# A change to a kernel

A Trainium2 kernel in raw Bass. Each change is traced through the code before it is run; then its result is given, and at the end why.

## The inputs

From the reference program:

~~~python
kernel_name = 'mk_decoder_preln_d1_seqx_r2_042e71'
~~~

The reference program's inputs, by name, type and shape:

~~~text
x: float32 [2, 2048, 512]
ctx_1024: float32 [2, 77, 512]
mask_BxS2_bk0: bool [2, 77]
L0_attn_Wq: float32 [512, 512]
L0_attn_bq: float32 [512]
L0_attn_Wk: float32 [512, 512]
L0_attn_bk: float32 [512]
L0_attn_Wv: float32 [512, 512]
L0_attn_bv: float32 [512]
L0_xattn_Wq: float32 [512, 32]
L0_xattn_bq: float32 [32]
L0_xattn_Wk: float32 [512, 32]
L0_xattn_bk: float32 [32]
L0_xattn_Wv: float32 [512, 32]
L0_xattn_bv: float32 [32]
L0_xattn_Wout: float32 [512, 512]
L0_xattn_bout: float32 [512]
L0_ffn_Wg: float32 [8, 512]
L0_ffn_W1: float32 [8, 512, 2048]
L0_ffn_W2: float32 [8, 1024, 512]
~~~

## The kernel

This version passes the check below. Parts that the changes do not touch are left out, as marked.

~~~python
from contextlib import ExitStack
import concourse.bass as bass
from concourse import mybir
F32 = mybir.dt.float32
F32R = mybir.dt.float32r
BF16 = mybir.dt.bfloat16
U32 = mybir.dt.uint32
I32 = mybir.dt.int32
U8 = mybir.dt.uint8
ALU = mybir.AluOpType
ACT = mybir.ActivationFunctionType
AX = mybir.AxisListType
P = 128
D = 512
KC = D // P
NB, S = 2, 2048
N = NB * S
GT = 512
NG = S // GT
TI = GT // P
# ... lines 21 to 24 left out
CK, XH = 77, 32
PADW = 96
EX, TOPK, INNER = 8, 2, 1024
CAP = int(N * TOPK * 1.25 / EX)
ET = CAP // P
FJ = INNER // P
W1P, W2P = FJ, FJ // 2
# ... lines 32 to 43 stand in the diff
    table = nc.dram_tensor("slot_table", (TABLE, 2), U32, kind="Internal").ap()
    base = 16512
    front_at, ffn_at, keep_at = [0], [0], [0]
    def place(name, shape, dt, cursor):
        size = 2 if dt == BF16 else 1 if dt == U8 else 4
        for n in shape[1:]:
            size *= n
        t = nc.alloc_sbuf_tensor_at(name, list(shape), dt, offset=base + cursor[0])
        cursor[0] += (size + 31) // 32 * 32
        return t
    def keep(name, shape, dt=F32):
        return place(name, shape, dt, keep_at)
    ident = keep("ident", [P, P])
    tri = keep("tri", [P, P], BF16)
    onesb = keep("onesb", [P, P], BF16)
# ... lines 59 to 66 left out
    wqk = keep("wqk", [P, KC, NB * PADW])
    wgp = keep("wgp", [P, KC, PADW])
    sbias = keep("sbias", [P, NB, CK])
    maskf = keep("maskf", [P, NB, CK])
    kv = keep("kv", [P, PAIRS, PW])
    half_neg = keep("half_neg", [P, TI])
# ... lines 73 to 75 left out
    iota8i = keep("iota8i", [P, EX], I32)
    tok = keep("tok", [P, TI, TOPK])
    toki = keep("toki", [P, TI, TOPK], I32)
# ... lines 79 to 88 stand in the diff
    den = keep("den", [P, 2, 2, 4])
    zz = keep("zz", [P, 2, 2, 4])
    smax = keep("smax", [P, TI])
    ssum = keep("ssum", [P, TI])
    sinv = keep("sinv", [P, TI])
    lg = keep("lg", [P, TI, EX])
    top = keep("top", [P, TI, EX])
    topi = keep("topi", [P, TI, EX], U32)
    gd = keep("gd", [P, TI])
    ge = keep("ge", [P, TI])
# ... lines 99 to 102 left out
    hot = keep("hot", [P, TI, EX], BF16)
    pos = keep("pos", [P, TI, EX])
# ... lines 105 to 121 left out
    def fr(name, shape, dt=F32):
        return place(name, shape, dt, front_at)
    wq_hi, wq_lo, wk_hi, wk_lo = (fr(n, [P, KC, D], F32R) for n in ("wq_hi", "wq_lo", "wk_hi", "wk_lo"))
    x_in = fr("x_in", [P, TI, D])
    xn = fr("xn", [P, TI, D])
# ... lines 127 to 142 left out
    xr = [fr(f"xr{i}", [P, TI, D]) for i in range(2)]
    xn2 = xn
    xn3 = fr("xn3", [P, TI, D])
    vp = fr("vp", [CK, NB * D])
    sc = fr("sc", [P, TI, CK])
    sT_at = front_at[0]
    sT = fr("sT", [CK, TI * P])
# ... lines 150 to 155 left out
    xT2 = alias("xT2", [P, KC, GT], F32, k_at)
    xT3 = alias("xT3", [P, KC, GT], F32, k_at + 8192)
# ... lines 158 to 174 left out
    def ff(name, shape, dt=F32):
# ... lines 176 to 189 left out
    assert base + ffn_at[0] <= nc.sbuf_usable_end, ffn_at
    with ExitStack() as ctx:
        pg = ctx.enter_context(nc.psum_tensor("pg", [P, 4, 512], F32))
        pt = [ctx.enter_context(nc.psum_tensor(f"pt{i}", [P, 512], F32)) for i in range(2)]
        pj = [ctx.enter_context(nc.psum_tensor(f"pj{i}", [P, 512], F32)) for i in range(2)]
        def sem(name):
            return ctx.enter_context(nc.semaphore(name))
# ... lines 197 to 202 left out
        s_xset = sem("xattn_psum_ready")
        s_xev = sem("xattn_copied")
        s_vpev = sem("vp_copied")
# ... lines 206 to 212 stand in the diff
        s_t = sem("xT_psum_ready")
        s_thi = sem("xT_hi_ready")
        s_tlo = sem("xT_lo_ready")
# ... lines 216 to 231 left out
        s_oev = sem("attn_scaled")
        s_xn2 = sem("xn2_ready")
        s_bt = sem("B_transposes_ready")
        s_btev = sem("B_transposes_copied")
        s_s = sem("scores_psum_ready")
        s_sev = sem("scores_copied")
# ... lines 238 to 240 left out
        s_e = sem("score_exp_ready")
        s_x2p = sem("xattn_out_psum_ready")
        s_x2t = sem("x2_tile_ready")
        s_xn3 = sem("xn3_ready")
        s_lgp = sem("logits_psum_ready")
        s_lgev = sem("logits_copied")
        s_gd = sem("gate_diff_ready")
        s_ge = sem("gate_exp_ready")
        s_hot = sem("onehot_ready")
        s_pos = sem("positions_psum_ready")
        s_posev = sem("positions_copied")
        s_dest = sem("slots_ready")
        s_scat = sem("slots_written")
        s_st = sem("x2_x3_stored")
# ... lines 255 to 282 left out
        def wait_alone(engine, semaphore, value):
            engine.to_reg(value)
            engine.wait_ge(s_const, 2)
            engine.wait_ge(semaphore, value)
        @block.sync
        def _(sp):
            for dst, src in ((wk_raw[:], wk.rearrange("(k p) n -> p k n", p=P)),
                             (wq_raw[:], wq.rearrange("(k p) n -> p k n", p=P))):
                sp.dma_start(dst, src).then_inc(s_setup_in, 16)
            sp.dma_start(x_in[:], x_g[0, 0]).then_inc(s_xin, 16)
            for dst, src in ((wv_sb[:], wv.rearrange("(k p) n -> p k n", p=P)),
# ... lines 294 to 299 left out
                sp.dma_start(dst, src).then_inc(s_setup_in, 16)
            sp.wait_ge(s_const, 1)
            sp.dma_start(table_t, tabinit[:].bitcast(U32)).then_inc(s_init, 16)
            sp.dma_start(x3d[N:N + P, :], zrow[:]).then_inc(s_init, 16)
            sp.dma_start(out[N:N + P, :], zrow[:]).then_inc(s_init, 16)
            sp.wait_ge(s_vpev, NB)
            sp.wait_ge(s_xev, 3)
            sp.wait_ge(s_init, 48)
            with sp.Fori(0, NB) as b:
                x_b = batch_of(x_g, b)
                out_b, x3_b = batch_of(out_g, b), batch_of(x3_g, b)
                for g in range(1, NG):
                    sp.wait_ge(s_xn, b * NG + g)
                    sp.dma_start(x_in[:], x_b[g]).then_inc(s_xin, 16)
                for g in range(2):
                    sp.dma_start(xr[g][:], x_b[g]).then_inc(s_xr, 16)
                    wait_alone(sp, s_xr, b * 16 * NG + 16 * (g + 1))
                wait_alone(sp, s_xn, b * NG + NG)
                with sp.If(b < NB - 1):
                    sp.dma_start(x_in[:], x_g[NB - 1, 0]).then_inc(s_xin, 16)
# ... lines 320 to 326 stand in the diff
                        sp.dma_start(xr[g % 2][:], x_b[g + 2]).then_inc(s_xr, 16)
            def piece(e, s):
                if s < W1P:
                    return w1[e, s]
                return w2[e].rearrange("(q f p) n -> q p f n", q=W2P, p=P)[s - W1P]
            def dst(s):
                t = stage[s % STG]
                return t[:] if s < W1P else t[:].rearrange("p (f n) -> p f n", f=2)
            sp.wait_ge(s_kv, NB)
            for s in range(WP):
                if s == STG:
                    sp.wait_ge(s_meta, 1)
                    sp.dma_start(etab_next[:], table_t[:, 0:ET]).then_inc(s_etab, 16)
                if s >= STG:
                    sp.wait_ge(s_w_lo, s - STG + 1)
                sp.dma_start(dst(s), piece(0, s)).then_inc(s_wst[s % STG], 16)
            with sp.Fori(1, EX) as e:
                sp.wait_ge(s_etc, e)
                sp.dma_start(etab_next[:], table_t[:, bass.ds(e * ET, ET)]).then_inc(s_etab, 16)
                for s in range(WP):
                    sp.wait_ge(s_w_lo, e * WP + s - STG + 1)
                    if s < W1P:
                        src = w1[bass.ds(e, 1), s].rearrange("o p n -> (o p) n")
                    else:
                        src = w2[bass.ds(e, 1)].rearrange("o (q f p) n -> (o q) p f n",
                                                          q=W2P, p=P)[s - W1P]
                    sp.dma_start(dst(s), src).then_inc(s_wst[s % STG], 16)
            sp.wait_ge(s_etc, EX)
            sp.dma_start(etab_next[:], table_t[:, EX * ET:(EX + 1) * ET]).then_inc(s_etab, 16)
            tiles = sp.value_load(meta[0:1, 1, EX:EX + 1], min_val=0, max_val=EX * ET)
            wait_alone(sp, s_add, 16 * tiles)
        @block.gpsimd
        def _(pool):
# ... lines 360 to 371 left out
            step(p.memset(onesb[:], 1.0))
            step(p.affine_select(out=tri[:], in_=onesb[:], compare_op=ALU.is_gt, fill=0.0, base=0,
# ... lines 374 to 376 left out
            p.memset(wqk[:], 0.0)
            p.memset(wgp[:], 0.0)
            p.memset(half_neg[:], -0.5)
            p.memset(half_pos[:], 0.5)
            p.memset(minus1[:], -1.0)
            p.memset(carry[:], 0.0)
# ... lines 383 to 389 left out
            with pool.Fori(0, NB) as b:
                n[0] = 0
                def link(ins):
                    n[0] += 1
# ... lines 394 to 404 stand in the diff
                        if g == 0 and i == 0:
                            ins = p.tensor_copy(k_sum[:], kf[i % 2][:])
                        else:
                            wait_alone(pool, s_ks, b * NG * TI + g * TI + i)
                            ins = p.tensor_tensor(k_sum[:], k_sum[:], kf[i % 2][:], ALU.add)
                        ins.then_inc(s_ks, 1)
                def sigma(g):
                    wait_alone(pool, s_s2, b * NG + g + 1)
                    link(p.tensor_scalar(sig[:, :, 0], mv2[:, :, 1], CK / (CK - 1.0), None, ALU.mult))
                    link(p.tensor_tensor(sig[:, :, 1], sig[:, :, 0], half_pos[:], ALU.pow))
                    link(p.tensor_scalar(sig[:, :, 2], sig[:, :, 1], SIG_EPS, None, ALU.add))
                    p.tensor_tensor(sig[:, :, 3], sig[:, :, 2], minus1[:], ALU.pow).then_inc(s_sig, 1)
                def scatter(g):
                    wait_alone(pool, s_dest, b * NG + g + 1)
                    for c in range(TI * TOPK):
                        p.indirect_dma_start(
                            out=table, out_offset=bass.IndirectOffsetOnAxis(ap=dest[:, c:c + 1], axis=0),
                            in_=pack[:, c, :], in_offset=None).then_inc(s_scat, 16)
                rsqrt_var()
                for g in range(NG):
# ... lines 425 to 439 stand in the diff
                    p.indirect_dma_start(
                        out=xg[:, i, :], out_offset=None, in_=x3d,
                        in_offset=bass.IndirectOffsetOnAxis(ap=src_tab[:, t0 + i, 0:1], axis=0)
# ... lines 443 to 446 left out
            with pool.Fori(0, EX) as e:
                count = pool.value_load(meta[0:1, 0, bass.ds(e, 1)], min_val=0, max_val=CAP)
                tb = pool.value_load(meta[0:1, 1, bass.ds(e, 1)], min_val=0, max_val=EX * ET)
# ... lines 450 to 453 left out
                def ahead(c, tiles, from_next):
                    wait_alone(pool, s_xet, tb + 4 * c + CHUNKS[c])
                    if from_next:
                        wait_alone(pool, s_etab, 16 * (e + 2))
                        gather(etab_next, 0, tiles)
                    else:
                        gather(etab, 4 * (c + 1), tiles)
                def add_rows(c):
                    for i in range(CHUNKS[c]):
# ... lines 463 to 465 left out
                        p.indirect_dma_start(
                            out=out, out_offset=bass.IndirectOffsetOnAxis(ap=etab[:, t, 0:1], axis=0),
                            in_=ost[i % 2][:], in_offset=None, compute_op=ALU.add).then_inc(s_add, 16)
# ... lines 469 to 483 left out
        def _(act):
            a = nc.scalar
            act.wait_ge(s_setup_in, 16 * SETUP_LOADS)
            a.activation(wk_hi[:], wk_raw[:], ACT.Copy).then_inc(s_whi, 1)
            a.activation(wq_hi[:], wq_raw[:], ACT.Copy).then_inc(s_whi, 1)
            act.wait_ge(s_const, 2)
            a.activation(ones_r[:], ones[0:1, :], ACT.Copy)
            a.activation(bk_hi[:], bk_row[:], ACT.Copy).then_inc(s_whi, 1)
            for b in range(NB):
                act.wait_ge(s_xset, 3 + b)
                a.activation(vp[:, b * D:(b + 1) * D], pg[0:CK, b, :], ACT.Copy).then_inc(s_vpev, 1)
            with act.Fori(0, NB) as b:
                JG = 2 * TI
                def turned_hi(g):
                    for k in range(KC):
                        act.wait_ge(s_t, b * NG * KC + g * KC + k + 1)
                        a.activation(xT_hi[:, k, :], pt[k % 2][:], ACT.Copy).then_inc(s_thi, 1)
                def job(g, j):
# ... lines 502 to 505 left out
                    bias = 0.0 if j < TI else bq_c[:, j - TI:j - TI + 1]
                    a.activation(fe[j % 2][:], pj[j % 2][:], ACT.Exp, bias=bias)
                    a.activation(frl[j % 2][:], pj[j % 2][:], ACT.Relu, bias=bias).then_inc(s_feat, 1)
                def khi(g, i):
                    act.wait_ge(s_fm, b * NG * JG + g * JG + i + 1)
                    a.activation(k_hi[:, i, :], kf[i % 2][:], ACT.Copy).then_inc(s_khi, 1)
                for g in range(NG):
                    turned_hi(g)
                    act.wait_ge(s_xn, b * NG + g + 1)
                    if g:
                        act.wait_ge(s_g, b * NG + g)
                    a.activation(xn_hi[:], xn[:], ACT.Copy).then_inc(s_xnhi, 1)
# ... lines 518 to 521 left out
                act.wait_ge(s_g, (b + 1) * NG)
                for c in range(2):
                    a.activation(gT[:, c, :], pg[:, c, :], ACT.Copy)
# ... lines 525 to 552 stand in the diff
                        w2_hi[:, 2 * (s - W1P):2 * (s - W1P) + 2].rearrange("p f n -> p (f n)"))
            def split(e, s, final=None):
                act.wait_ge(s_wst[s % STG], e * (16 * WP // STG) + 16 * (s // STG + 1))
                if final is not None:
                    act.wait_ge(s_h, final * FJ + s + 1)
                a.activation(w_dst(s), stage[s % STG][:], ACT.Copy).then_inc(s_w_hi, 1)
            def evac_x(first, tiles):
                for i in tiles:
                    act.wait_ge(s_xet, first + i + 1)
                    a.activation(xe_hi[:, :, i * P:(i + 1) * P],
                                 pt[i % 2][:].rearrange("p (k t) -> p k t", k=KC), ACT.Copy).then_inc(s_xehi, 1)
# ... lines 564 to 566 left out
            with act.Fori(0, EX) as e:
                count = act.value_load(meta[0:1, 0, bass.ds(e, 1)], min_val=0, max_val=CAP)
                tb = act.value_load(meta[0:1, 1, bass.ds(e, 1)], min_val=0, max_val=EX * ET)
                ib = act.value_load(meta[0:1, 2, bass.ds(e, 1)], min_val=0, max_val=EX * 3)
                def jobs(c):
                    w = CHUNKS[c] * P
                    act.wait_ge(s_y, tb + 4 * c)
                    for j in range(FJ + 1):
                        if j < FJ:
# ... lines 576 to 578 left out
                            a.activation(gl[j % 2][:, 0:w], pg[:, j % 2, 0:w], ACT.Gelu).then_inc(s_gl, 1)
                        if j >= 1:
                            act.wait_ge(s_hp, (ib + c) * FJ + j)
                            a.activation(hg_hi[:, j - 1, 0:w], hp[(j - 1) % 2][:, 0:w],
                                         ACT.Copy).then_inc(s_hghi, 1)
                        if c == 0 and 2 <= j < 2 + W2P:
                            split(e, W1P + j - 2)
                def outs(c, last, ahead):
                    per = W1P // CHUNKS[c]
                    following = tb + 4 * c + CHUNKS[c]
                    for i in range(CHUNKS[c]):
# ... lines 590 to 602 left out
                        a.activation(ost[i % 2][:], pj[i % 2][:], ACT.Copy,
                                     scale=etab[:, t, 1:2].bitcast(F32)).then_inc(s_yev, 1)
# ... lines 605 to 617 left out
        def _(pe):
# ... lines 619 to 622 left out
            mm = nc.tensor.matmul
# ... lines 624 to 634 left out
            mm(pt[1][:, NB * CK:2 * NB * CK], bq_b[:], kT[:], start=True, stop=True).then_inc(s_xset, 1)
            for b in range(NB):
                for r in range(KC):
                    mm(pg[0:CK, b, :], vT[:, b * CK:(b + 1) * CK], wout_sb[:, r, :], start=r == 0, stop=False)
                mm(pg[0:CK, b, :], ones[0:1, 0:CK], bout_sb[:], start=False, stop=True).then_inc(s_xset, 1)
# ... lines 640 to 643 left out
            with pe.Fori(0, NB) as b:
                JG = 2 * TI
                def turn(g):
                    pe.wait_ge(s_xn, b * NG + g + 1)
# ... lines 648 to 675 left out
                def gram(g):
                    pe.wait_ge(s_xnlo, b * NG + g + 1)
                    for i in range(TI):
                        pe.wait_ge(s_klo, b * NG * TI + g * TI + i + 1)
                        for c in range(KC):
                            m = slice(c * P, (c + 1) * P)
                            ins = three(pg[:, c, :], xn_hi[:, i, m], xn_lo[:, i, m], k_hi[:, i, :], k_lo[:, i, :],
# ... lines 683 to 692 left out
                mm(pj[0][0:1, :], ones[:, 0:1], k_sum[:], start=True, stop=True).then_inc(s_krow, 1)
                pe.wait_ge(s_krev, b + 1)
                for m in range(KC):
                    mm(pj[1][:, m:m + 1], ksum_row[0:1, m * P:(m + 1) * P], ones[0:1, 0:1], start=True, stop=True)
                pe.wait_ge(s_gev, b + 1)
                for m in range(KC):
                    cols = slice(m * P, (m + 1) * P)
                    for c in range(KC):
                        mm(pt[0][:, cols], gT[:, c, cols], wv_sb[:, c, cols], start=c == 0, stop=False)
# ... lines 702 to 707 stand in the diff
                            pe.wait_ge(s_oev, n - 1)
                        for q in range(PAIRS):
                            ins = mm(pg[:, 2 * (i % 2) + q // 2, (q % 2) * PW:(q % 2 + 1) * PW],
# ... lines 711 to 788 stand in the diff
                for i in tiles:
                    if i >= 2:
                        pe.wait_ge(s_xelo, first + i - 1)
                    for k in range(KC):
                        ins = nc.tensor.transpose(pt[i % 2][:, k * P:(k + 1) * P], xg[:, i, k * P:(k + 1) * P], ident[:])
                    ins.then_inc(s_xet, 1)
            turn_rows(0, range(CHUNKS[0]), CHUNKS[0])
            with pe.Fori(0, EX) as e:
                count = pe.value_load(meta[0:1, 0, bass.ds(e, 1)], min_val=0, max_val=CAP)
                tb = pe.value_load(meta[0:1, 1, bass.ds(e, 1)], min_val=0, max_val=EX * ET)
                ib = pe.value_load(meta[0:1, 2, bass.ds(e, 1)], min_val=0, max_val=EX * 3)
                def up(c, tiles):
                    w = tiles * P
                    pe.wait_ge(s_xelo, tb + 4 * c + CHUNKS[c])
                    for j in range(FJ):
# ... lines 804 to 807 left out
                        for half in range(2):
                            m = slice(half * P, (half + 1) * P)
                            for k in range(KC):
                                ins = three(pg[:, 2 * half + j % 2, 0:w], w1_hi[:, j, k, m], w1_lo[:, j, k, m],
# ... lines 812 to 853 left out
        def _(dve):
# ... lines 855 to 870 left out
            v.tensor_scalar(vT[:], pj[1][:, 0:NB * CK], xbv_sb[:], None, ALU.add).then_inc(s_xev, 1)
# ... lines 872 to 875 left out
            for m in range(KC):
                v.tensor_copy(wqk[:, m, :].rearrange("p (b c) -> p b c", b=NB)[:, :, 0:CK],
                              pt[m // 3][:, m % 3 * NB * CK:(m % 3 + 1) * NB * CK]
                              .rearrange("p (b c) -> p b c", b=NB))
            v.tensor_copy(sbias[:], pt[1][:, NB * CK:2 * NB * CK].rearrange("p (b c) -> p b c", b=NB)
                          ).then_inc(s_xev, 1)
            v.tensor_scalar(maskf[:].rearrange("p b c -> p (b c)"), mask_sb[:], -1e-32, None, ALU.mult)
# ... lines 883 to 885 left out
            v.tensor_copy(wgp[:, :, 0:EX], wg_sb[:]).then_inc(s_xev, 1)
            dve.wait_ge(s_xev, 3)
            with dve.Fori(0, NB) as b:
                n[0] = 0
                ns = [0]
                JG = 2 * TI
                def link(ins, alone=False):
# ... lines 893 to 914 stand in the diff
                        dve.wait_ge(s_thi, b * NG * KC + g * KC + k + 1)
                        low(xT_lo[:, k, :], pt[k % 2][:], xT_hi[:, k, :]).then_inc(s_tlo, 1)
                def job(g, j):
                    m = b * NG * JG + g * JG + j
                    dve.wait_ge(s_feat, m + 1)
                    if j < TI:
# ... lines 921 to 923 left out
                        dst = kf[j % 2][:]
                    else:
                        dst = qT[:, j - TI, g * GT:(g + 1) * GT]
                    v.scalar_tensor_tensor(dst, fe[j % 2][:], 1.0, frl[j % 2][:], ALU.min, ALU.add
# ... lines 928 to 934 stand in the diff
                    low(xn_lo[:], xn[:], xn_hi[:]).then_inc(s_xnlo, 1)
                    for j in range(JG):
                        job(g, j)
# ... lines 938 to 941 left out
                        if g + 1 < NG:
                            if j == 0:
                                stats_in(g + 1, range(2))
                            if j == 1:
                                link(stats_in(g + 1, range(2, TI)))
# ... lines 947 to 953 stand in the diff
                ins.then_inc(s_gev, 1)
                dve.wait_ge(s_kv, b + 1)
                kvp = pt[0][:].rearrange("p (q c) -> p q c", q=PAIRS)
                v.tensor_copy(kv[0:HD, :, 0:HD], kvp[0:HD, :, 0:HD])
                v.tensor_copy(kv[HD:P, :, HW:HW + HD], kvp[HD:P, :, HD:P])
                v.tensor_copy(kv[0:HD, :, HD], pj[1][0:HD, 0:PAIRS])
                v.tensor_copy(kv[HD:P, :, HW + HD], pj[1][HD:P, 0:PAIRS]).then_inc(s_kvev, 1)
                def attention_out(g):
                    x1 = xr[g % 2]
                    dve.wait_ge(s_xr, 16 * (b * NG + g + 1))
                    for pair in range(TI // 2):
                        for q in range(2):
                            dve.wait_ge(s_o, b * NG * TI + g * TI + 2 * pair + q + 1)
                            ins = v.tensor_scalar(den[:, q], pg[:, 2 * q:2 * q + 2, HD:HD + 3 * HW + 1:HW],
                                                  Z_EPS, None, ALU.add)
                        link(ins)
                        for q in range(2):
                            ins = v.reciprocal(zz[:, q], den[:, q])
                        link(ins)
                        for q in range(2):
                            v.tensor_tensor(
                                fe[q][:].rearrange("p (a h c) -> p a h c", a=2, h=4),
                                pg[:, 2 * q:2 * q + 2, 0:4 * HW].rearrange("p a (h w) -> p a h w", w=HW)[:, :, :, 0:HD],
                                zz[:, q].unsqueeze(3).broadcast_to([P, 2, 4, HD]), ALU.mult).then_inc(s_oev, 1)
                        dve.wait_ge(s_oev, b * NG * TI + g * TI + 2 * pair + 2)
                        for q in range(2):
                            i = 2 * pair + q
# ... lines 981 to 993 stand in the diff
                        ins = v.bn_stats(st2[:, i, :], sc[:, i, :])
                    link(ins, True)
# ... lines 996 to 1001 stand in the diff
                                              ALU.subtract, ALU.mult)
                    link(ins)
                    link(v.tensor_tensor(sc[:], sc[:], maskf[:, bass.ds(b, 1), :].broadcast_to([P, TI, CK]), ALU.add))
                    link(v.tensor_reduce(smax[:], sc[:], AX.X, ALU.max))
                    v.tensor_tensor(sc[:], sc[:], smax[:].unsqueeze(2).broadcast_to([P, TI, CK]),
# ... lines 1007 to 1032 stand in the diff
                        ins = v.max(top[:, i, :], lg[:, i, :])
                    link(ins, True)
                    for i in range(TI):
                        ins = v.max_index(topi[:, i, :], top[:, i, :], lg[:, i, :])
                    v.tensor_tensor(gd[:], top[:, :, 1], top[:, :, 0], ALU.subtract).then_inc(s_gd, 1)
                    dve.wait_ge(s_gd, b * NG + g + 1)
                    link(v.tensor_copy(ef[:], topi[:, :, 0:TOPK]))
                    link(v.tensor_tensor(oh[:].rearrange("p i k e -> p (i k) e"),
# ... lines 1041 to 1055 stand in the diff
                    link(v.tensor_scalar(kept[:], pe_[:], float(CAP), None, ALU.is_lt))
                    link(v.tensor_tensor(slot[:], slot[:], trash[:], ALU.subtract))
                    link(v.tensor_tensor(slot[:], slot[:], kept[:], ALU.mult))
                    dve.wait_ge(s_scat, 16 * TI * TOPK * (b * NG + g))
                    v.tensor_tensor(dest[:], slot[:].rearrange("p i k -> p (i k)"),
                                    trash[:].rearrange("p i k -> p (i k)"), ALU.add)
                    v.tensor_copy(pack[:, :, 0], tok[:].rearrange("p i k -> p (i k)"))
                    v.tensor_copy(pack[:].bitcast(F32)[:, :, 1],
                                  gate[:].rearrange("p i k -> p (i k)")).then_inc(s_dest, 1)
# ... lines 1065 to 1080 stand in the diff
            n[0] = 0
            step(v.tensor_scalar(cnt[:], carry[0:1, :], float(CAP), None, ALU.min))
            v.tensor_copy(metaf[:, 0, 0:EX], cnt[:])
            v.tensor_scalar(more[:, 0, :], cnt[:], float(CHUNKS[0] * P), None, ALU.is_gt)
            step(v.tensor_scalar(more[:, 1, :], cnt[:], float((CHUNKS[0] + CHUNKS[1]) * P), None, ALU.is_gt))
            v.scalar_tensor_tensor(need_i[:], more[:, 0, :], 1.0, more[:, 1, :], ALU.add, ALU.add)
            step(v.tensor_scalar(need_t[:], more[:, 0, :], float(CHUNKS[1]), float(CHUNKS[0]), ALU.mult, ALU.add))
            step(v.scalar_tensor_tensor(need_t[:], more[:, 1, :], float(CHUNKS[2]), need_t[:], ALU.mult, ALU.add))
            v.tensor_tensor_scan(metaf[:, 1, 1:EX + 1], need_t[:], zero8[:], 0.0, ALU.add, ALU.add)
            step(v.tensor_tensor_scan(metaf[:, 2, 1:EX + 1], need_i[:], zero8[:], 0.0, ALU.add, ALU.add))
# ... lines 1091 to 1101 left out
            def evac_x(first, tiles):
# ... lines 1103 to 1109 left out
            with dve.Fori(0, EX) as e:
# ... lines 1111 to 1113 left out
                def jobs(c):
                    w = CHUNKS[c] * P
                    for j in range(FJ + 1):
                        if j < FJ:
                            dve.wait_ge(s_gl, (ib + c) * FJ + j + 1)
                            dve.wait_ge(s_hglo, (ib + c) * FJ + max(j - 1, 0))
                            v.tensor_tensor(hp[j % 2][:, 0:w], gl[j % 2][:, 0:w], pg[:, 2 + j % 2, 0:w],
                                            ALU.mult).then_inc(s_hp, 1)
# ... lines 1122 to 1175 left out
~~~

## The check

Each version is built for the chip and then run in the instruction-level simulator with its race detector on. The run must end, and the outputs must be finite and agree with the reference within bounds. A version can fail by a data race, a semaphore race, a deadlock, NaN or inf, wrong values, a read of memory that it has not written, or a refusal by the build. The simulator fills memory that was never written with NaN and refuses most reads of bytes that still belong to an earlier tile.

## Change 1, to the kernel above

~~~diff
--- before.py
+++ after.py
@@ -32,12 +32,13 @@
 WP = W1P + W2P
 STG = 4
 CHUNKS = [4, 4, 2]
+POS = TI * PADW
 SLOTS = EX * CAP
 PHANTOM = CAP
 TRASH = SLOTS + PHANTOM
 TABLE = TRASH + N * TOPK
 LN_EPS, Z_EPS, SIG_EPS = 1e-5, 1e-6, 1e-8
-DVE_B, POOL_B = 112, 24
+DVE_B, POOL_B = 112, 32
 def decoder(nc, x, wq, wk, wv, bq, bk, bv, ctxT, xwqT, xbq, xwk, xbk, xwv4, xbv4, wout, bout,
             mask, wg, w1, w2, out):
     x3d = nc.dram_tensor("x3_rows", (N + P, D), F32, kind="Internal").ap()
@@ -79,10 +80,9 @@
     trash = keep("trash", [P, TI, TOPK])
     trashi = keep("trashi", [P, TI, TOPK], I32)
     carry = keep("carry", [P, EX])
-    st = keep("st", [P, TI, 6])
-    mv = keep("mv", [P, TI, 2])
-    rstd = keep("rstd", [P, TI])
-    var_e = keep("var_e", [P, TI])
+    st, mv = ([keep(f"{n}{q}", [P, TI, w]) for q in range(2)] for n, w in (("st", 6), ("mv", 2)))
+    var_e, rstd, neg_mean, shift = ([keep(f"{n}{q}", [P, TI]) for q in range(2)]
+                                    for n in ("var_e", "rstd", "neg_mean", "shift"))
     st2 = keep("st2", [P, TI, 6])
     mv2 = keep("mv2", [P, TI, 2])
     sig = keep("sig", [P, TI, 4])
@@ -206,7 +206,9 @@
         s_init = sem("dram_initialised")
         s_xin = sem("x_in_loaded")
         s_stat = sem("stats_ready")
+        s_stat2 = sem("second_stats_ready")
         s_rstd = sem("rstd_ready")
+        s_rstd2 = sem("second_rstd_ready")
         s_xn = sem("xn_ready")
         s_xnhi = sem("xn_hi_ready")
         s_xnlo = sem("xn_lo_ready")
@@ -320,7 +322,7 @@
                 for g in range(NG):
                     sp.wait_ge(s_x2t, (b * NG + g + 1) * TI)
                     sp.dma_start(out_b[g], xr[g % 2][:]).then_inc(s_st, 16)
-                    sp.wait_ge(s_xn3, b * NG + g + 1)
+                    sp.wait_ge(s_xn3, (b * NG + g + 1) * TI)
                     sp.dma_start(x3_b[g], xn3[:]).then_inc(s_st, 16)
                     wait_alone(sp, s_st, b * 32 * NG + 32 * (g + 1))
                     if g + 2 < NG:
@@ -394,11 +396,27 @@
                     ins.then_inc(s_pool, 1)
                     wait_alone(pool, s_pool, b * POOL_B + n[0])
                 ns = [0]
+                def inverse_std(q):
+                    link(p.tensor_scalar(var_e[q][:], mv[q][:, :, 1], LN_EPS, None, ALU.add))
+                    return p.tensor_tensor(rstd[q][:], var_e[q][:], half_neg[:], ALU.pow)
+                def shift_of(q):
+                    return p.tensor_tensor(shift[q][:], neg_mean[q][:], rstd[q][:], ALU.mult)
                 def rsqrt_var():
                     ns[0] += 1
-                    wait_alone(pool, s_stat, b * 3 * NG + ns[0])
-                    link(p.tensor_scalar(var_e[:], mv[:, :, 1], LN_EPS, None, ALU.add))
-                    p.tensor_tensor(rstd[:], var_e[:], half_neg[:], ALU.pow).then_inc(s_rstd, 1)
+                    wait_alone(pool, s_stat, b * 2 * NG + ns[0])
+                    inverse_std(0).then_inc(s_rstd, 1)
+                def norm2():
+                    ns[0] += 1
+                    wait_alone(pool, s_stat, b * 2 * NG + ns[0])
+                    p.tensor_scalar(neg_mean[0][:], mv[0][:, :, 0], -1.0, None, ALU.mult)
+                    link(inverse_std(0))
+                    shift_of(0).then_inc(s_rstd, 1)
+                def norm3(g):
+                    wait_alone(pool, s_stat2, b * NG + g + 1)
+                    wait_alone(pool, s_xn3, (b * NG + g) * TI)
+                    p.tensor_scalar(neg_mean[1][:], mv[1][:, :, 0], -1.0, None, ALU.mult)
+                    link(inverse_std(1))
+                    shift_of(1).then_inc(s_rstd2, 1)
                 def k_sums(g):
                     for i in range(TI):
                         wait_alone(pool, s_fm, b * NG * 2 * TI + g * 2 * TI + i + 1)
@@ -425,15 +443,15 @@
                     k_sums(g)
                     if g + 1 < NG:
                         rsqrt_var()
-                for g in range(NG + 1):
+                for g in range(NG + 2):
                     if g < NG:
-                        rsqrt_var()
-                    if g >= 1:
-                        rsqrt_var()
+                        norm2()
+                    if 1 <= g <= NG:
+                        norm3(g - 1)
                     if g < NG:
                         sigma(g)
-                    if g >= 1:
-                        scatter(g - 1)
+                    if g >= 2:
+                        scatter(g - 2)
                 assert n[0] == POOL_B, n[0]
             def gather(src_tab, t0, tiles):
                 for i in range(tiles):
@@ -525,28 +543,36 @@
                 act.wait_ge(s_krow, b + 1)
                 a.activation(ksum_row[:], pj[0][0:1, :], ACT.Copy).then_inc(s_krev, 1)
                 nt = [0]
+                BT = (2 * TI + 1) * NG
                 def turned(dst):
-                    for k in range(KC):
-                        nt[0] += 1
-                        act.wait_ge(s_bt, b * (2 * KC + 1) * NG + nt[0])
-                        a.activation(dst[:, k, :], pt[0][:], ACT.Copy).then_inc(s_btev, 1)
-                for g in range(NG + 1):
+                    bank = pt[nt[0] % 2]
+                    nt[0] += 1
+                    act.wait_ge(s_bt, b * BT + nt[0])
+                    a.activation(dst, bank[0:dst.shape[0]].rearrange("p (k t) -> p k t", t=P) if len(dst.shape) == 3
+                                 else bank[0:dst.shape[0], :], ACT.Copy).then_inc(s_btev, 1)
+                def normalise(dst, src, q, done, dstT):
+                    for i in range(TI + 1):
+                        if i < TI:
+                            a.activation(dst[:, i, :], src[:, i, :], ACT.Identity, bias=shift[q][:, i:i + 1],
+                                         scale=rstd[q][:, i:i + 1]).then_inc(done, 1)
+                        if i >= 1:
+                            turned(dstT[:, :, (i - 1) * P:i * P])
+                for g in range(NG + 2):
                     if g < NG:
-                        act.wait_ge(s_xn2, b * NG + g + 1)
-                        turned(xT2)
-                    if g >= 1:
-                        turned(xT3)
+                        act.wait_ge(s_rstd, b * 2 * NG + NG + g + 1)
+                        normalise(xn2, xr[g % 2], 0, s_xn2, xT2)
+                    if 1 <= g <= NG:
+                        act.wait_ge(s_rstd2, b * NG + g)
+                        act.wait_ge(s_st, 32 * (b * NG + g - 1))
+                        normalise(xn3, xr[(g - 1) % 2], 1, s_xn3, xT3)
+                    if g >= 2:
+                        act.wait_ge(s_gd, b * NG + g - 1)
+                        a.activation(ge[:], gd[:], ACT.Exp).then_inc(s_ge, 1)
                     if g < NG:
                         act.wait_ge(s_ex, b * NG + g + 1)
                         a.activation(sc[:], sc[:], ACT.Exp).then_inc(s_e, 1)
-                    if g >= 1:
-                        act.wait_ge(s_gd, b * NG + g)
-                        a.activation(ge[:], gd[:], ACT.Exp).then_inc(s_ge, 1)
-                    if g < NG:
-                        nt[0] += 1
-                        act.wait_ge(s_bt, b * (2 * KC + 1) * NG + nt[0])
-                        a.activation(sT[:], pt[0][0:CK, :], ACT.Copy).then_inc(s_btev, 1)
-                assert nt[0] == (2 * KC + 1) * NG
+                        turned(sT[:])
+                assert nt[0] == BT
             act.wait_ge(s_meta, 1)
             def w_dst(s):
                 return (w1_hi[:, s].rearrange("p k n -> p (k n)") if s < W1P else
@@ -702,6 +728,8 @@
                     ins = mm(pt[0][:, cols], ksum_row[0:1, cols], bv_row[0:1, cols], start=False, stop=True)
                 ins.then_inc(s_kv, 1)
                 def attend(g, tiles):
+                    if g >= 2 and tiles[0] == 0:
+                        pe.wait_ge(s_x2t, (b * NG + g - 1) * TI)
                     for i in tiles:
                         n = b * NG * TI + g * TI + i
                         if g or i >= 2:
@@ -711,78 +739,78 @@
                                      qT[:, q, g * GT + i * P:g * GT + (i + 1) * P], kv[:, q, :], start=True, stop=True)
                         ins.then_inc(s_o, 1)
                 nt = [0]
-                BT = (2 * KC + 1) * NG
-                def bank_free():
-                    if nt[0]:
-                        pe.wait_ge(s_btev, b * BT + nt[0])
+                BT = (2 * TI + 1) * NG
+                def bank():
+                    if nt[0] >= 2:
+                        pe.wait_ge(s_btev, b * BT + nt[0] - 1)
                     nt[0] += 1
-                def turn_b(src):
-                    for k in range(KC):
-                        bank_free()
-                        for i in range(TI):
-                            ins = nc.tensor.transpose(pt[0][:, i * P:(i + 1) * P], src[:, i, k * P:(k + 1) * P],
-                                                      ident[:])
-                        ins.then_inc(s_bt, 1)
+                    return pt[(nt[0] - 1) % 2]
+                def turn_and_multiply(src, done, turned, g, out, w, ready):
+                    for i in range(TI + 1):
+                        if i < TI:
+                            pe.wait_ge(done, (b * NG + g) * TI + i + 1)
+                            to = bank()
+                            for k in range(KC):
+                                ins = nc.tensor.transpose(to[:, k * P:(k + 1) * P], src[:, i, k * P:(k + 1) * P],
+                                                          ident[:])
+                            ins.then_inc(s_bt, 1)
+                        if i >= 1:
+                            pe.wait_ge(s_btev, b * BT + nt[0] - (1 if i < TI else 0))
+                            for k in range(KC):
+                                ins = mm(out[:, (i - 1) * PADW:i * PADW], turned[:, k, (i - 1) * P:i * P], w(k),
+                                         start=k == 0, stop=k == KC - 1)
+                    ins.then_inc(ready, 1)
                 def scores(g):
-                    pe.wait_ge(s_xn2, b * NG + g + 1)
-                    turn_b(xn2)
+                    if g:
+                        pe.wait_ge(s_sev, b * NG + g)
+                    turn_and_multiply(xn2, s_xn2, xT2, g, pj[0],
+                                      lambda k: wqk[:, k, bass.ds(b * PADW, PADW)], s_s)
+                def logits(g):
+                    if g:
+                        pe.wait_ge(s_lgev, b * NG + g)
+                    turn_and_multiply(xn3, s_xn3, xT3, g, pj[1], lambda k: wgp[:, k, :], s_lgp)
+                def turn_exp(g):
+                    pe.wait_ge(s_e, b * NG + g + 1)
+                    to = bank()
+                    for i in range(TI):
+                        ins = nc.tensor.transpose(to[0:CK, i * P:(i + 1) * P], sc[:, i, :], ident[:])
+                    ins.then_inc(s_bt, 1)
+                def values(g):
                     pe.wait_ge(s_btev, b * BT + nt[0])
+                    pe.wait_ge(s_oev, (b * NG + min(g + 2, NG)) * TI)
                     for i in range(TI):
-                        for k in range(KC):
-                            ins = mm(pj[0][:, i * PADW:(i + 1) * PADW], xT2[:, k, i * P:(i + 1) * P],
-                                     wqk[:, k, bass.ds(b * PADW, PADW)], start=k == 0, stop=k == KC - 1)
-                    ins.then_inc(s_s, 1)
-                def values(g):
-                    pe.wait_ge(s_e, b * NG + g + 1)
-                    bank_free()
-                    for i in range(TI):
-                        ins = nc.tensor.transpose(pt[0][0:CK, i * P:(i + 1) * P], sc[:, i, :], ident[:])
-                    ins.then_inc(s_bt, 1)
-                    pe.wait_ge(s_btev, b * BT + nt[0])
-                    for i in range(TI):
-                        if i >= 2:
-                            pe.wait_ge(s_x2t, b * NG * TI + g * TI + i - 1)
-                        bank = pj[1] if i % 2 == 0 else pt[1]
-                        mm(bank[:], sT[:, i * P:(i + 1) * P], vp[:, bass.ds(b * D, D)],
+                        mm(pg[:, i, :], sT[:, i * P:(i + 1) * P], vp[:, bass.ds(b * D, D)],
                            start=True, stop=True).then_inc(s_x2p, 1)
-                def logits(g):
-                    pe.wait_ge(s_xn3, b * NG + g + 1)
-                    turn_b(xn3)
-                    pe.wait_ge(s_btev, b * BT + nt[0])
-                    if g + 1 < NG:
-                        pe.wait_ge(s_sev, b * NG + g + 2)
-                    for i in range(TI):
-                        for k in range(KC):
-                            ins = mm(pj[0][:, i * PADW:(i + 1) * PADW], xT3[:, k, i * P:(i + 1) * P], wgp[:, k, :],
-                                     start=k == 0, stop=k == KC - 1)
-                    ins.then_inc(s_lgp, 1)
                 def positions(g):
                     pe.wait_ge(s_hot, b * NG + g + 1)
-                    bank = pj[0]
+                    if g:
+                        pe.wait_ge(s_posev, b * NG + g)
                     for i in range(TI):
                         for q in range(i + 1):
-                            mm(bank[:, i * EX:(i + 1) * EX], (tri if q == i else onesb)[:], hot[:, q, :],
+                            mm(pj[0][:, POS + i * EX:POS + (i + 1) * EX], (tri if q == i else onesb)[:], hot[:, q, :],
                                start=q == 0, stop=q == i)
                     for q in range(TI):
-                        ins = mm(bank[:, TI * EX:(TI + 1) * EX], onesb[:], hot[:, q, :], start=q == 0, stop=q == TI - 1)
+                        ins = mm(pj[0][:, POS + TI * EX:POS + (TI + 1) * EX], onesb[:], hot[:, q, :],
+                                 start=q == 0, stop=q == TI - 1)
                     ins.then_inc(s_pos, 1)
                 pe.wait_ge(s_kvev, b + 1)
                 attend(0, range(TI))
-                for g in range(NG + 1):
+                for g in range(NG + 2):
+                    if 1 <= g <= NG:
+                        values(g - 1)
                     if g < NG:
                         scores(g)
-                    if g >= 1:
+                    if 1 <= g <= NG:
                         logits(g - 1)
+                    if g >= 2:
+                        positions(g - 2)
                     if g + 1 < NG:
                         attend(g + 1, range(2))
-                    if g >= 1:
-                        positions(g - 1)
+                    if g < NG:
+                        turn_exp(g)
                     if g + 1 < NG:
                         attend(g + 1, range(2, TI))
-                    if g < NG:
-                        values(g)
-                    if g >= 1:
-                        pe.wait_ge(s_posev, b * NG + g)
+                assert nt[0] == BT
             pe.wait_ge(s_meta, 1)
             def turn_rows(first, tiles, total):
                 pe.wait_ge(s_xg, 16 * (first + total))
@@ -893,22 +921,21 @@
                     n[0] += 1
                     ins.then_inc(s_dve, 1)
                     (wait_alone if alone else wait)(dve, s_dve, b * DVE_B + n[0])
-                def aggregate():
+                def aggregate(q=0):
                     for i in range(TI):
-                        ins = v.bn_aggr(mv[:, i, :], st[:, i, :])
-                    ins.then_inc(s_stat, 1)
-                    ns[0] += 1
-                def normalise(dst, src):
-                    dve.wait_ge(s_rstd, b * 3 * NG + ns[0])
+                        ins = v.bn_aggr(mv[q][:, i, :], st[q][:, i, :])
+                    ins.then_inc(s_stat2 if q else s_stat, 1)
+                def normalise(g):
+                    dve.wait_ge(s_rstd, b * 2 * NG + g + 1)
                     for i in range(TI):
-                        ins = v.tensor_scalar(dst[:, i, :], src[:, i, :], mv[:, i, 0:1], rstd[:, i:i + 1],
+                        ins = v.tensor_scalar(xn[:, i, :], x_in[:, i, :], mv[0][:, i, 0:1], rstd[0][:, i:i + 1],
                                               ALU.subtract, ALU.mult)
-                    return ins
+                    ins.then_inc(s_xn, 1)
                 def stats_in(g, tiles):
                     if tiles[0] == 0:
                         dve.wait_ge(s_xin, 16 * (b * NG + g + 1))
                     for i in tiles:
-                        ins = v.bn_stats(st[:, i, :], x_in[:, i, :])
+                        ins = v.bn_stats(st[0][:, i, :], x_in[:, i, :])
                     return ins
                 def turned_lo(g):
                     for k in range(KC):
@@ -928,7 +955,7 @@
                                            ).then_inc(s_fm, 1)
                 link(stats_in(0, range(TI)), True)
                 aggregate()
-                normalise(xn, x_in).then_inc(s_xn, 1)
+                normalise(0)
                 for g in range(NG):
                     turned_lo(g)
                     dve.wait_ge(s_xnhi, b * NG + g + 1)
@@ -947,7 +974,7 @@
                             if j == 2:
                                 aggregate()
                             if j == 5:
-                                normalise(xn, x_in).then_inc(s_xn, 1)
+                                normalise(g + 1)
                 dve.wait_ge(s_g, (b + 1) * NG)
                 for c in range(2, KC):
                     ins = v.tensor_copy(gT[:, c, :], pg[:, c, :])
@@ -981,13 +1008,12 @@
                             ins = v.tensor_tensor(x1[:, i, :], x1[:, i, :], fe[q][:], ALU.add)
                         link(ins)
                         for q in range(2):
-                            ins = v.bn_stats(st[:, 2 * pair + q, :], x1[:, 2 * pair + q, :])
+                            ins = v.bn_stats(st[0][:, 2 * pair + q, :], x1[:, 2 * pair + q, :])
                     link(ins, True)
                     aggregate()
-                    normalise(xn2, x1).then_inc(s_xn2, 1)
-                def softmax(g):
+                def score_stats(g):
                     dve.wait_ge(s_s, b * NG + g + 1)
-                    v.tensor_tensor(sc[:], pj[0][:, 0:TI * PADW].rearrange("p (i c) -> p i c", c=PADW)[:, :, 0:CK],
+                    v.tensor_tensor(sc[:], pj[0][:, 0:POS].rearrange("p (i c) -> p i c", c=PADW)[:, :, 0:CK],
                                     sbias[:, bass.ds(b, 1), :].broadcast_to([P, TI, CK]), ALU.add).then_inc(s_sev, 1)
                     dve.wait_ge(s_sev, b * NG + g + 1)
                     for i in range(TI):
@@ -996,6 +1022,7 @@
                     for i in range(TI):
                         ins = v.bn_aggr(mv2[:, i, :], st2[:, i, :])
                     ins.then_inc(s_s2, 1)
+                def softmax(g):
                     dve.wait_ge(s_sig, b * NG + g + 1)
                     for i in range(TI):
                         ins = v.tensor_scalar(sc[:, i, :], sc[:, i, :], mv2[:, i, 0:1], sig[:, i, 3:4],
@@ -1007,26 +1034,24 @@
                                     ALU.subtract).then_inc(s_ex, 1)
                 def cross_out(g):
                     x2 = xr[g % 2]
-                    dve.wait_ge(s_e, b * NG + g + 1)
-                    link(v.tensor_reduce(ssum[:], sc[:], AX.X, ALU.add))
-                    link(v.reciprocal(sinv[:], ssum[:]))
                     for i in range(TI + 1):
                         m = b * NG * TI + g * TI + i
                         if i < TI:
                             dve.wait_ge(s_x2p, m + 1)
-                            bank = pj[1] if i % 2 == 0 else pt[1]
-                            v.scalar_tensor_tensor(x2[:, i, :], bank[:], sinv[:, i:i + 1], x2[:, i, :],
+                            v.scalar_tensor_tensor(x2[:, i, :], pg[:, i, :], sinv[:, i:i + 1], x2[:, i, :],
                                                    ALU.mult, ALU.add).then_inc(s_x2t, 1)
                         if i >= 1:
                             dve.wait_ge(s_x2t, m)
-                            ins = v.bn_stats(st[:, i - 1, :], x2[:, i - 1, :])
+                            ins = v.bn_stats(st[1][:, i - 1, :], x2[:, i - 1, :])
                     link(ins, True)
-                    aggregate()
-                    dve.wait_ge(s_st, 32 * (b * NG + g))
-                    normalise(xn3, x2).then_inc(s_xn3, 1)
+                    aggregate(1)
+                def sums(g):
+                    dve.wait_ge(s_e, b * NG + g + 1)
+                    link(v.tensor_reduce(ssum[:], sc[:], AX.X, ALU.add))
+                    link(v.reciprocal(sinv[:], ssum[:]))
                 def route(g):
                     dve.wait_ge(s_lgp, b * NG + g + 1)
-                    v.tensor_copy(lg[:], pj[0][:, 0:TI * PADW].rearrange("p (i c) -> p i c", c=PADW)[:, :, 0:EX]
+                    v.tensor_copy(lg[:], pj[1][:, 0:TI * PADW].rearrange("p (i c) -> p i c", c=PADW)[:, :, 0:EX]
                                   ).then_inc(s_lgev, 1)
                     wait_alone(dve, s_lgev, b * NG + g + 1)
                     for i in range(TI):
@@ -1041,15 +1066,16 @@
                                          ef[:].rearrange("p i k -> p (i k)").unsqueeze(2).broadcast_to([P, TI * TOPK, EX]),
                                          iota8[:].unsqueeze(1).broadcast_to([P, TI * TOPK, EX]), ALU.is_equal))
                     v.tensor_tensor(hot[:], oh[:, :, 0, :], oh[:, :, 1, :], ALU.add).then_inc(s_hot, 1)
+                def gates(g):
                     dve.wait_ge(s_ge, b * NG + g + 1)
                     link(v.tensor_scalar(gs[:], ge[:], 1.0, None, ALU.add))
                     link(v.reciprocal(gate[:, :, 0], gs[:]))
                     link(v.tensor_tensor(gate[:, :, 1], ge[:], gate[:, :, 0], ALU.mult))
                 def place_tokens(g):
                     dve.wait_ge(s_pos, b * NG + g + 1)
-                    link(v.tensor_tensor(pos[:], pj[0][:, 0:TI * EX].rearrange("p (i e) -> p i e", e=EX),
+                    link(v.tensor_tensor(pos[:], pj[0][:, POS:POS + TI * EX].rearrange("p (i e) -> p i e", e=EX),
                                          carry[:].unsqueeze(1).broadcast_to([P, TI, EX]), ALU.add))
-                    v.tensor_tensor(carry[:], pj[0][:, TI * EX:(TI + 1) * EX], carry[:], ALU.add).then_inc(s_posev, 1)
+                    v.tensor_tensor(carry[:], pj[0][:, POS + TI * EX:POS + (TI + 1) * EX], carry[:], ALU.add).then_inc(s_posev, 1)
                     link(v.tensor_tensor(ohp[:], oh[:], pos[:].unsqueeze(2).broadcast_to([P, TI, TOPK, EX]), ALU.mult))
                     link(v.tensor_reduce(pe_[:], ohp[:], AX.X, ALU.add))
                     v.scalar_tensor_tensor(slot[:], ef[:], float(CAP), pe_[:], ALU.mult, ALU.add)
@@ -1065,16 +1091,21 @@
                     dve.wait_ge(s_dest, b * NG + g + 1)
                     v.tensor_scalar(tok[:], tok[:], float(GT), None, ALU.add)
                     link(v.tensor_scalar(trash[:], trash[:], float(GT * TOPK), None, ALU.add))
-                for g in range(NG + 1):
+                for g in range(NG + 2):
                     if g < NG:
                         attention_out(g)
-                    if g >= 1:
+                    if 1 <= g <= NG:
                         cross_out(g - 1)
+                    if g >= 2:
+                        route(g - 2)
+                    if g < NG:
+                        score_stats(g)
+                    if g >= 2:
+                        gates(g - 2)
+                        place_tokens(g - 2)
                     if g < NG:
                         softmax(g)
-                    if g >= 1:
-                        route(g - 1)
-                        place_tokens(g - 1)
+                        sums(g)
                 assert n[0] == DVE_B, n[0]
             dve.wait_ge(s_scat, 16 * TI * TOPK * NB * NG)
             dve.wait_ge(s_st, 32 * NB * NG)
~~~

### Trace

1. Hunks in order.
- Constants: `POS` = 4·96 = 384; `POOL_B` 24 → 32.
- `st`, `mv`, `var_e`, `rstd` become pairs; new pairs `neg_mean`, `shift`; new `s_stat2`, `s_rstd2`.
- SP: `s_xn3` is counted per tile.
- Pool: `norm2`, `norm3`; loop of NG+2 trips; `scatter(g-2)`.
- ACT: takes over normalisation into `xn2`/`xn3`; `turned` alternates `pt[0]`/`pt[1]`; BT = 9·4 = 36.
- PE: `attend` waits on `s_x2t`; scores into `pj[0]`, logits into `pj[1]`, values into `pg[:, i]`, positions into `pj[0][:, 384:424]`; new order.
- DVE: `aggregate(q)`, `score_stats`, `sums`, `gates`; new order.

2. Counts. Pool links per batch: `rsqrt_var` 4·1, `norm2` 4·2, `norm3` 4·2, `sigma` 4·3 = 32, equal to `POOL_B`. The old code had 12·1 + 12 = 24. DVE links only move, so 112 stands. `s_stat` and `s_rstd` rise 4 + 4 = 2·NG per batch, matching `b * 2 * NG`. `bank()` on PE and `turned` on ACT are each called 4 + 4 + 1 per group = 36 times. The sequence per trip is scores, logits, `turn_exp` on PE and xn2, xn3, `turned(sT)` on ACT, so the bank parities agree.

3. Orders with b = 0.
PE: attend(0); trip 0: scores0, attend1a, turn_exp0, attend1b; trip 1: values0, scores1, logits0, attend2a, turn_exp1, attend2b; trip 2: values1, scores2, logits1, positions0, attend3a, turn_exp2, attend3b; trip 3: values2, scores3, logits2, positions1, turn_exp3; trip 4: values3, logits3, positions2; trip 5: positions3.
DVE trip 2: attention_out2, cross_out1, route0, score_stats2, gates0, place_tokens0, softmax2, sums2.

4. Deadlock? Trip 0: attention_out0 → `norm2` → ACT normalise → scores0 → score_stats0 → `sigma` → softmax0 → exp → turn_exp0 and sums0; a straight chain. attend1a waits `s_oev` ≥ 3, 4, given in attention_out0. attend1b needs 5, 6 from attention_out1 pair 0, which needs `s_o` ≥ 6 from attend1a: met. values0 needs `s_oev` ≥ 8, which needs attend1b, already issued. attend2a waits `s_x2t` ≥ 4 from cross_out0, which needs values0 only. Trip 2: attention_out2 needs `s_xr` ≥ 48; SP reloads `xr[0]` after `s_xn3` ≥ 4 (ACT trip 1) and `s_st` ≥ 32: met. logits1 waits `s_lgev` ≥ 1; route0 follows cross_out1, which needs values1, issued earlier. ACT trip 2 waits `s_gd` ≥ 1 (route0) before `s_ex` ≥ 3; gates0 waits `s_ge` ≥ 1 before softmax2; the order fits. positions0 needs `s_hot` ≥ 1 from route0. Trips 4 and 5: values3 needs `s_oev` ≥ 16, route3 needs logits3, `scatter(3)` needs place_tokens3. No cycle appears.

5. `pg`. values(g) writes banks 0–3 after `s_oev` ≥ (g+2)·4, the last reader of attend(g+1). attend(g+2) overwrites after `s_x2t` ≥ (g+1)·4, all four reads of cross_out(g). For g = 2, 3: values3 overwrites what cross_out2 read. Is that ordered? values3 follows logits2, which waits `s_xn3` ← `s_rstd2` ← `s_stat2` ← cross_out2's `aggregate(1)`; the chain closes it.

6. `pj[1]`. logits(g) waits `s_lgev` ≥ g. logits0 overwrites the columns read in the `kv` copy; `pe.wait_ge(s_kvev, b + 1)` precedes it. route(g) reads after `s_lgp`.

7. `pj[0]` now holds scores (columns 0:384) and positions (384:424) in one 2 KiB bank, all 128 partitions. The Trainium skill, PSUM — Partial Sum Buffer, states that two engines on the same bank and quadrant collide even at disjoint columns, so the guard must be by bank.
First question: can positions0 write while score_stats2 reads columns 0:384? positions0 waits only `s_hot` ≥ 1 (no `s_posev` wait at g = 0). On DVE, `s_hot` is raised by the last instruction of route0, and the next DVE work is score_stats2: `dve.wait_ge(s_s, 3)` then the read of `pj[0][:, 0:POS]`. `s_s` = 3 was raised by scores2, earlier in PE's trip 2. So the increment of `s_hot` releases PE's writes to `pj[0]` and, in the same moment, DVE proceeds to read `pj[0]`. Does anything between order them? Before positions0, logits1 waits `s_lgev` ≥ 1 (route0's first line), `s_xn3` and `s_btev`; ACT's xn3 normalise waits `s_rstd2` ≥ 2 and `s_st` ≥ 32, none of which depend on `s_sev` ≥ 3. The old line `pe.wait_ge(s_sev, b * NG + g + 2)` left with the old `logits`. The only remaining PE wait on `s_sev` is in scores(g), value g, which is 2 here and covers score_stats1. In the other direction score_stats2 does not wait on `s_pos`. The two accesses to the bank are unordered; the same holds for positions1 against score_stats3.

8. Second question: scores3 writes `pj[0]` after `s_sev` ≥ 3; place_tokens0 reads columns 384:424 after score_stats2 on DVE. scores3 follows values2, which waits `s_oev` ≥ 16 from attention_out3, later on DVE than place_tokens0 with its links: closed. The zero region: each group's `start=True` clears bits only, and groups are issued one after the other, never interleaved, so sums stay right.

9. Statistics buffers. ACT reads `rstd[0]`, `shift[0]` in trip g; `norm2` of g+1 rewrites after `s_stat` from attention_out(g+1), which follows score_stats(g) ← `s_s` ← `s_xn2` = all four tiles: ordered. `norm3` waits `s_xn3` ≥ g·4 explicitly. `neg_mean` is written unlinked, then read by `shift_of` after two linked later Pool instructions; the waits on `s_pool` for these cover the earlier write of `neg_mean` too. `mv[1]` rewrite by cross_out(g+1) follows values(g+1); the previous `norm3` read of `mv[1]` feeds logits(g), which comes after values(g+1)? In trip 2 values1 precedes scores2 and logits1, while logits0 was in trip 1, before values1: ordered.

10. Remaining reads. `sinv` from sums(g) is read by cross_out(g) before sums(g+1). `sc` rewritten by score_stats(g+1): turn_exp(g) precedes scores(g+1) on PE, so `s_s` covers it. `sT` rewrite follows turn_exp(g+1), after values(g). `xn2` rewrite by ACT follows its `s_bt` waits for the earlier transposes. `xn3` rewrite waits `s_st` ≥ 32·(g−1). `ge` rewrite in trip 3 needs `s_gd` ≥ 2, after gates0. `oh`, `ef`, `hot`: route1 follows place_tokens0, which waited `s_pos`. The Identity activation uses fp32 `[P,1]` pointers for bias and scale, and computes x·rstd − mean·rstd. SBUF growth is a few hundred bytes.

11. Weighing. Counts agree, no cycle was found, and operands are legal. The open fault is step 7: in batch 0, trip 2, the positions0 matmuls write bank `pj[0]` while score_stats2 may read it, with no semaphore in either direction. The missing order is structural, though the columns are disjoint, so detection depends on the detector treating the bank as the unit; actual overlap in time depends on how late logits1 finishes. The forecast is a PSUM bank conflict reported as a data race.

Verdict before the run: it fails with a data race (chance of passing: 30 in 100).

### Result

The version failed with a data race.

~~~text
PsumBankConflict: PSUM bank conflict (core 0): PE WRITE(pj0) and the earlier DVE READ(pj0) both use PSUM bank 6, partitions 0-31, and nothing orders them: the earlier instruction is DVE instruction #284 and engine PE is only synchronized with DVE instructions through #283.
Prior Instruction I-8129 : DVE TensorTensor wait:S[scores_psum_ready]>=R[DVE_tmp_7560] out=[dt.float32@sc_147_set:[[308, 128], [1, 308]]] in=[dt.float32@pj0_set:[[512, 128], [96, 4], [1, 77]], dt.float32@sbias_62_set:R[DVE_tmp_7863][[154, 128], [0, 4], [1, 77]]] op=AluOpType.add  update:S[scores_copied]++1
Current Instruction I-3872 :  PE Matmult wait:S[onehot_ready]>=R[PE_tmp_2583] out=[dt.float32@pj0_set+384:[[512, 128], [1, 8]]] in=[dt.bfloat16@hot_104_set:[[32, 128], [1, 8]], dt.bfloat16@tri_50_set:[[128, 128], [1, 128]]] start_tensor_calc=True stop_tensor_calc=True tile_size=(128, 128) tile_position=(0, 0) 
~~~

## Trying a fix

Step 7 found this fault: PE's write to `pj0` at offset 384, released by `onehot_ready`, meets DVE #284, the score read raising `scores_copied`, while PE knows only #283. `positions(g)` needs `s_sev` for group g+2; waiting there leaves logits free.

~~~diff
--- before.py
+++ after.py
@@ -783,4 +783,5 @@
                            start=True, stop=True).then_inc(s_x2p, 1)
                 def positions(g):
+                    pe.wait_ge(s_sev, b * NG + min(g + 3, NG))
                     pe.wait_ge(s_hot, b * NG + g + 1)
                     if g:
~~~

positions0 and positions1 now follow the score reads of groups 2 and 3; later calls need only `s_sev` = 4 per batch, already reached. No cycle arises: scores(g+2) precedes positions(g) on PE, and score_stats(g+2) precedes the `s_pos` wait on DVE. The reverse direction is closed by `s_oev` before scores3. No count or space changes. What remains is a hidden second fault in left-out lines or at the batch boundary. Chance of passing: 85 in 100.

The patched version passed the check.

The patched version passed, so the pair that the message named is now ordered; it was not run on a chip. This is a cure: `positions(g)` waits for the increment of the very score read that it could meet. It gives up the overlap that the bank forbids, holds what PE issues after `positions` too, and keeps the new loops. A wait on `s_sev` ≥ `b * NG + min(g + 2, NG)` at the head of the new `logits` would by the code also order the pair, but would hold the transposes of `xn3` too; the old one stood after them.

## Why change 1 failed

The deciding rule is that a PE write and a DVE read of one PSUM bank on the same partitions need an order, disjoint columns included; the Trainium skill, PSUM — Partial Sum Buffer, states it. Before the change, the score read preceded `route(g - 1)` on DVE, and `logits` also waited on `s_sev` ≥ `b * NG + g + 2`.

On a chip (not run), by that page, any overlap in time raises `PSUM_COLLISION` and gives the reader mostly wrong data.

The trace in hindsight. Step 7 decided it, with the right pair, the right values and the removed `s_sev` wait. Its second pair, `positions(1)` against `score_stats(3)`, is closed in the patched version by the same line (value 4).

Step 5 is false for the last group: "after `s_oev` ≥ (g+2)·4". The code has `min(g + 2, NG)`, so g = 3 waits for 16, not 20.

The message settles step 11's doubt: the detector works by bank and partitions, not by columns. Step 2's "112 stands" rested partly on left-out lines; the version built, so `assert n[0] == DVE_B` held. The failing run stopped at the conflict and so does not confirm step 8's closure of `scores(3)` against `place_tokens(0)`. The passing run bears it out: the patch adds no wait on `s_posev` before `scores(3)`, and the `s_oev` ≥ 16 wait in `values(2)` orders that pair, as step 8 says.

To carry over. When two results share one PSUM bank at disjoint columns and the engine loops are reordered, check each matmul into that bank against every DVE or ACT access to the bank on the same quadrants of 32 partitions, not only the readers of its own columns. A wait on a semaphore covers the other engine only up to the instruction that raised it, so look at that engine's next instruction.
